# A change to a kernel

A Trainium2 kernel in raw Bass. Each change is traced through the code before it is run; then its result is given, and at the end why.

## The inputs

From the reference program:

~~~python
kernel_name = 'mk_adaln_ffn_d1_seqx_r8_1f7107'
~~~

The reference program's inputs, by name, type and shape:

~~~text
x: float32 [32, 32, 256]
itok_B_1_198: int32 [32]
L0_cond_weights: float32 [200, 32, 32]
L0_ffn_gate_w: float32 [256, 8]
L0_ffn_w1: float32 [8, 256, 1024]
L0_ffn_b1: float32 [8, 1024]
L0_ffn_w2: float32 [8, 1024, 256]
L0_ffn_b2: float32 [8, 256]
L0_ffn_wd: float32 [8, 256, 32]
L0_ffn_wu: float32 [8, 32, 256]
L0_ffn_sw1: float32 [256, 1024]
L0_ffn_sb1: float32 [1024]
L0_ffn_sw2: float32 [1024, 256]
L0_ffn_sb2: float32 [256]
L0_ffn_swd: float32 [256, 32]
L0_ffn_swu: float32 [32, 256]
~~~

## The kernel

This version passes the check below. Parts that the changes do not touch are left out, as marked.

~~~python
from contextlib import ExitStack
import concourse.bass as bass
from concourse import mybir
F32 = mybir.dt.float32
F32R = mybir.dt.float32r
BF16 = mybir.dt.bfloat16
I32 = mybir.dt.int32
U32 = mybir.dt.uint32
ALU = mybir.AluOpType
ACT = mybir.ActivationFunctionType
AX_X = mybir.AxisListType.X
P = 128
B, C, D = 32, 32, 256
T = B * C
NT = T // P
SPT = P // C
E, K = 8, 2
H = 4 * D
RANK = 32
CAP = int(T * 1.25 / E)
SLOTS = K * CAP
SHARED_SCALE = 0.2
KD = D // P
NF = H // P
HT = NF + 1
HALF = T // 2
HTILES = HALF // P
QUARTER = HALF // 2
QTILES = QUARTER // P
EARLY = HTILES + QTILES
LAST = E + 2
ROW = D + 4
VALUES = 5
ST = (SLOTS + P - 1) // P
ST_ROWS = [min(P, SLOTS - s * P) for s in range(ST)]
LEAST = K * T // E
TILES = [ST] * (E - 1) + [LEAST // P]
SCATTERS = sum(TILES)
CHUNKS = 4
LATE_LO = 1
FC = H // CHUNKS
# ... lines 42 to 50 stand in the diff
WARM_UP = 4
# ... lines 52 to 57 stand in the diff
N_BIAS = N_BIAS1 + N_SBIAS1
LOW = 3 * RANK
LOW_GATE = LOW + 2 * E
def build(nc, x, itok, cond_w, gate_w, w1, b1, w2, b2, wd, wu, sw1, sb1, sw2, sb2, swd, swu, out, slot_rows, cond_rows):
    with ExitStack() as ctx:
        def sb(name, shape, dt=F32):
            return ctx.enter_context(nc.sbuf_tensor(name, shape, dt))
        def bank(name):
            return ctx.enter_context(nc.psum_tensor(name, [P, 512], F32))
        def sem(name):
            return ctx.enter_context(nc.semaphore(name))
        hid_ps = [bank(f"hid_ps{i}") for i in range(3)]
        y_ps = [bank(f"y_ps{i}") for i in range(2)]
        turn_ps = [bank(f"turn_ps{i}") for i in range(2)]
        row_ps = bank("row_ps")
        ident = sb("ident", [P, P])
        before = sb("before", [P, P], BF16)
# ... lines 75 to 122 left out
        bias_rows = sb("bias_rows", [P, P])
        bias_t = sb("bias_t", [P, N_BIAS])
        less_high = sb("less_high", [P, 1])
        empty_row = sb("empty_row", [P, D])
# ... lines 127 to 133 stand in the diff
        xct_l = sb("xct_l", [P, KD, T], F32R)
        slot_in = [sb(f"slot_in{i}", [P, ST, D]) for i in range(2)]
        xs_h = sb("xs_h", [P, KD, SLOTS], F32R)
        xs_l = sb("xs_l", [P, KD, SLOTS], F32R)
        key_values = [sb(f"key_values{k}", [P, NT, VALUES, E * ST], BF16) for k in range(K)]
        low_gate_h, low_gate_l = [x[:, :, 0:LOW_GATE] for x in (xs_h, xs_l)]
# ... lines 140 to 142 left out
        y_row = sb("y_row", [P, ST, D])
        w1_raw = sb("w1_raw", [P, KD, H])
        wd_raw = sb("wd_raw", [P, KD, RANK])
        w2_raw = sb("w2_raw", [P, NF, D])
        wu_raw = sb("wu_raw", [P, D])
        w1_h = [sb(f"w1_h{i}", [P, KD, H], F32R) for i in range(2)]
        w1_l = [sb(f"w1_l{i}", [P, KD, H], F32R) for i in range(2)]
        wd_h = [sb(f"wd_h{i}", [P, KD, 3, RANK], F32R) for i in range(2)]
        wd_l = [sb(f"wd_l{i}", [P, KD, 3, RANK], F32R) for i in range(2)]
        w2_h = [sb(f"w2_h{i}", [P, NF, D], F32R) for i in range(2)]
# ... lines 153 to 160 stand in the diff
        low_s = sb("low_s", [P, HALF], F32R)
        low_last = xct_h[:, 0, 0:QUARTER]
        itok_in = sem("itok_in")
        x_loaded = [sem(f"x_loaded{h}") for h in range(2)]
# ... lines 165 to 170 left out
        cond_in = sem("cond_in")
        w1b_in = sem("w1b_in")
        slots_in = [sem(f"slots_in{i}") for i in range(2)]
        x_rows_out = [sem(f"x_rows_out{h}") for h in range(2)]
        spare_out = sem("spare_out")
        base_out = sem("base_out")
        combined = sem("combined")
# ... lines 178 to 195 stand in the diff
        gate_hi = sem("gate_hi")
        gate_lo = sem("gate_lo")
        logits_made = sem("logits_made")
        scores_copied = sem("scores_copied")
        bias_turned = sem("bias_turned")
        bias_ready = sem("bias_ready")
# ... lines 202 to 224 left out
        hid_made = sem("hid_made")
        hid_gelu = sem("hid_gelu")
# ... lines 227 to 240 left out
        slots_sided = sem("slots_sided")
        x_v = x.rearrange("b c f -> (b c) f").rearrange("(t p) f -> p t f", p=P)
        out_v = out[0:T, :].rearrange("(t p) f -> p t f", p=P)
# ... lines 244 to 267 stand in the diff
            if v > 0:
                return wd_h[par][:, :, :, :], wd_l[par][:, :, :, :]
            return [w[:, :, 0:LOW].rearrange("p k (g r) -> p k g r", g=3) for w in (low_gate_h, low_gate_l)]
        def made_count(u, j):
            if u == 1 and j == 0:
                return 2
            return hid_count(u, j) + (1 if u == 0 and j > 0 else 0)
        def hid_banks(u):
            if u == 0:
                six = [hid_ps[2], y_ps[1], y_ps[0], hid_ps[0], hid_ps[1], turn_ps[1]]
                return six + six[:HT - len(six)]
            if u == 1:
                return [row_ps] + [hid_ps[j % 3] for j in range(1, HT)]
            return turn_ps + hid_ps + turn_ps[:1] + hid_ps
        def hid_bank(u, j):
            return hid_banks(u)[j]
# ... lines 284 to 290 stand in the diff
        TURNED_AT = 2
        def y_before(v):
            return EARLY + sum(KD if e < ROWS_FROM else TILES[e] for e in range(v - 2))
        block = ctx.enter_context(nc.Block())
        @block.sync
        def _(sp):
            at_rank = {}
            def load_first(v):
                if v == 1:
                    sp.wait_ge(order_known, 1)
                if v <= E:
                    e = at_rank[v] = sp.value_load(order[0:1, v - 1:v], min_val=0, max_val=E - 1)
                if v <= E:
                    sp.wait_ge(wd_lo, v)
                    sp.dma_start(wd_raw[:, :, :], wd_v[e]).then_inc(wd_in, 16)
                sp.wait_ge(wu_lo, v)
                for g in range(3):
                    sp.dma_start(wu_raw[g * RANK:(g + 1) * RANK, :], wu[e] if v <= E else swu).then_inc(wu_in, 16)
                sp.dma_start(wu_raw[LOW:LOW + 2, :],
                             (b2[e] if v <= E else sb2).partition_broadcast(2)).then_inc(wu_in, 16)
                sp.wait_ge(w1_lo, v * CHUNKS)
                sp.dma_start(w1_raw[:, :, :], w1_v[e] if v <= E else sw1_v).then_inc(w1_in, 16)
            def load_second(v):
                sp.wait_ge(w2_lo, v * CHUNKS)
                sp.dma_start(w2_raw[:, :, :], w2_v[at_rank[v]] if v <= E else sw2_v).then_inc(w2_in, 16)
            sp.dma_start(itok_col[:, :], itok.rearrange("(b a) -> b a", a=1)).then_inc(itok_in, 16)
# ... lines 317 to 323 stand in the diff
            sp.dma_start(w2_raw[:, :, :], sw2_v).then_inc(w2_in, 16)
            for g in range(3):
                sp.dma_start(wu_raw[g * RANK:(g + 1) * RANK, :], swu).then_inc(wu_in, 16)
# ... lines 327 to 335 stand in the diff
            sp.dma_start(spare_v, empty_row[0:64, :].unsqueeze(1).to_broadcast([64, SLOTS // 64, D])).then_inc(spare_out, 16)
            sp.wait_ge(x_loaded[1], 16)
            sp.dma_start(out_v[:, EARLY:NT, :], x_in[:, EARLY:NT, :]).then_inc(base_out, 16)
            sp.wait_ge(base_done, HTILES)
            sp.dma_start(out_v[:, 0:HTILES, :], base[:, 0:HTILES, :]).then_inc(base_out, 16)
            load_first(2)
            load_second(2)
            sp.wait_ge(base_done, EARLY)
            sp.dma_start(out_v[:, HTILES:EARLY, :], base[:, HTILES:EARLY, :]).then_inc(base_out, 16)
# ... lines 345 to 347 left out
            sp.wait_ge(spare_out, 16)
            sp.wait_ge(combined, 16 * SCATTERS)
            sp.dma_start(base[:, EARLY:NT, :], out_v[:, EARLY:NT, :]).then_inc(sums_back, 16)
            for t in range(EARLY, NT):
                cols = slice(0, D if t < NT - 1 else P)
                sp.wait_ge(base_done, t + 1)
                sp.dma_start(out_v[:, t, cols], base[:, t, cols]).then_inc(base_out, 16)
            sp.wait_ge(base_out, 16 * (4 + QTILES))
        @block.gpsimd
        def _(pool):
            pool.memset(ident[:, :], 0.0).then_inc(ident_made, 1)
# ... lines 359 to 363 left out
            pool.indirect_dma_start(
                out=cond_g[:, :], out_offset=None, in_=cond_v,
                in_offset=bass.IndirectOffsetOnAxis(ap=itok_col[:, 0:1].bitcast(U32), axis=0)).then_inc(cond_in, 16)
# ... lines 367 to 388 left out
            def wd_hi_part(v, par):
                if v >= 2:
                    pool.wait_ge(hid_made, hid_before(v))
# ... lines 392 to 399 left out
            def gather(e, par):
                if e >= 2:
                    pool.wait_ge(slots_turned, (e - 1) * KD)
                for s in range(TILES[e]):
                    n = ST_ROWS[s]
                    pool.indirect_dma_start(
                        out=slot_in[par][0:n, s, :], out_offset=None, in_=x_rows,
                        in_offset=bass.IndirectOffsetOnAxis(ap=slot_src[0:n, e, s:s + 1].bitcast(U32),
                                                            axis=0)).then_inc(slots_in[par], 16)
            def combine(e, par):
# ... lines 410 to 412 left out
                for i, s in enumerate(rows_tiles(e) if e >= ROWS_FROM else range(ST)):
# ... lines 414 to 416 left out
                    pool.indirect_dma_start(
                        out=out, out_offset=bass.IndirectOffsetOnAxis(ap=slot_tok[0:n, e, s:s + 1].bitcast(U32), axis=0),
                        in_=y_row[0:n, s, :], in_offset=None,
# ... lines 420 to 431 stand in the diff
                                 w2_raw[:, c * FT:(c + 1) * FT, :]).then_inc(w2_hi, 1)
            wu_hi_part(0, 0)
            ranks = [0]
            def rank(ins):
                ranks[0] += 1
                ins.then_inc(ranking, 1)
                pool.wait_ge(ranking, ranks[0])
            def rank_experts():
# ... lines 440 to 443 left out
                rank(pool.tensor_tensor(tie[:, :], tie[:, :], col_of[:, 0, :], ALU.subtract))
                rank(pool.tensor_tensor(is_more[:, :, :], tie[:, :].unsqueeze(1).to_broadcast([P, E, E]),
                                        tie[:, :].unsqueeze(2).to_broadcast([P, E, E]), ALU.subtract))
# ... lines 447 to 450 left out
                rank(pool.tensor_tensor(has_rank[:, :, :], rank_at[:, :].unsqueeze(1).to_broadcast([P, E, E]),
                                        row_of[:, :, :], ALU.subtract))
# ... lines 453 to 458 left out
                for i, s in enumerate(STEPS_AT):
                    ins = pool.tensor_scalar(steps_down[:, i, :], rank_at[:, :], float(s), float(STEP), ALU.is_ge, ALU.mult)
                ins.then_inc(rank_ready, 1)
            rank_experts()
            wd_hi_part(1, 1)
# ... lines 464 to 470 stand in the diff
            def period(e, par):
                if e + 2 < E:
                    gather(e + 2, par)
# ... lines 474 to 484 left out
        @block.scalar
        def _(act):
            act.dma_start(bias_rows[0:N_BIAS1, :], b1.rearrange("e (t p) -> (e t) p", p=P)).then_inc(biases_in, 16)
            act.dma_start(bias_rows[N_BIAS1:N_BIAS1 + N_SBIAS1, :],
                          sb1.rearrange("(t p) -> t p", p=P)).then_inc(biases_in, 16)
            def w1_chunk(v, par, c):
                if c == 0:
                    act.wait_ge(w1_in, 16 * (v + 1))
                act.activation(w1_h[par][:, :, c * FC:(c + 1) * FC], w1_raw[:, :, c * FC:(c + 1) * FC],
                               ACT.Copy).then_inc(w1_hi, 1)
            def w2_chunk(v, par, c):
# ... lines 496 to 499 left out
                act.activation(w2_h[par][:, c * FT:(c + 1) * FT, :], w2_raw[:, c * FT:(c + 1) * FT, :],
                               ACT.Copy).then_inc(w2_hi, 1)
            act.wait_ge(warm_set, 1)
# ... lines 503 to 534 stand in the diff
                    act.wait_ge(y_made, HTILES)
                if u == 0 and j < 3:
                    pass
                else:
                    act.wait_ge(hid_split, hid_count(u, j) - 3)
                src = hid_bank(u, j)
                if j == 0:
                    act.activation(gelu_f[2 * RANK:3 * RANK, 0, 0:n], src[2 * RANK:3 * RANK, 0:n], ACT.Gelu)
                    act.activation(low_s[0:LOW, 0:n], src[0:LOW, 0:n], ACT.Gelu).then_inc(hid_gelu, 1)
                else:
                    act.activation(gelu_f[:, j % 3, 0:n], src[:, 0:n], ACT.Gelu, bias=bias(j - 1))
                    act.activation(hid_h[:, j - 1, 0:n], src[:, 0:n], ACT.Gelu, bias=bias(j - 1)).then_inc(hid_gelu, 1)
            def slots_hi_part():
                for k in range(KD):
                    act.activation(xs_h[:, k, :], turn_ps[k][:, 0:SLOTS], ACT.Copy).then_inc(slots_hi, 1)
            shared_bias = lambda f: bias_t[:, N_BIAS1 + f:N_BIAS1 + f + 1]
# ... lines 551 to 571 stand in the diff
                gelu_tile(1, j, QUARTER, shared_bias)
            for c in range(CHUNKS):
                w1_chunk(1, 1, c)
            for c in range(CHUNKS):
# ... lines 576 to 579 left out
            def period(e, par):
# ... lines 581 to 583 left out
                for c in range(CHUNKS):
                    w1_chunk(e + 2, par, c)
# ... lines 586 to 588 left out
                for c in range(CHUNKS):
                    w2_chunk(e + 2, par, c)
                for m in range(KD if e < ROWS_FROM else 0):
                    act.wait_ge(y_made, y_before(e + 2) + (m + 1))
                    act.activation(y_t[:, m, :], y_ps[m][:, 0:SLOTS], ACT.Copy).then_inc(y_copied, 1)
# ... lines 594 to 597 left out
            act.wait_ge(base_done, NT + 1)
            act.dma_start(out_v[:, NT - 1, P:D], base[:, NT - 1, P:D]).then_inc(base_out, 16)
        @block.vector
# ... lines 601 to 607 stand in the diff
            dve.memset(less_high[RANK:2 * RANK, :], -1.0)
            dve.memset(less_high[LOW:LOW + 1, :], -1.0)
            dve.memset(low_s[LOW:LOW + 2, :].bitcast(F32), 1.0).then_inc(low_ready, 1)
            def w1_chunk(c, par, v):
                dve.wait_ge(w1_hi, v * CHUNKS + c + 1)
                cols = slice(c * FC, (c + 1) * FC)
                dve.tensor_tensor(w1_l[par][:, :, cols], w1_raw[:, :, cols], w1_h[par][:, :, cols].bitcast(F32),
                                  ALU.subtract).then_inc(w1_lo, 1)
            def w2_chunk(c, par, v):
                dve.wait_ge(w2_hi, v * CHUNKS + c + 1)
                rows = slice(c * FT, (c + 1) * FT)
                dve.tensor_tensor(w2_l[par][:, rows, :], w2_raw[:, rows, :], w2_h[par][:, rows, :].bitcast(F32),
                                  ALU.subtract).then_inc(w2_lo, 1)
            def wd_part(par, v):
                dve.wait_ge(wd_hi, v + 1)
                hi, lo = wd_pair(v, par)
                dve.tensor_tensor(lo, wd_raw[:, :, :].unsqueeze(2).to_broadcast([P, KD, 3, RANK]), hi.bitcast(F32),
                                  ALU.subtract).then_inc(wd_lo, 1)
# ... lines 626 to 630 left out
            def split_tile(u, j, n):
                dve.wait_ge(hid_gelu, hid_count(u, j))
                if j == 0:
                    lo = slice(2 * RANK, 3 * RANK)
                    dve.tensor_tensor(low_s[lo, 0:n], gelu_f[lo, 0, 0:n], low_s[lo, 0:n].bitcast(F32),
                                      ALU.subtract).then_inc(hid_split, 1)
                else:
                    dve.tensor_tensor(hid_l[:, j - 1, 0:n], gelu_f[:, j % 3, 0:n], hid_h[:, j - 1, 0:n].bitcast(F32),
                                      ALU.subtract).then_inc(hid_split, 1)
# ... lines 640 to 648 stand in the diff
            dve.tensor_tensor(low_gate_h[:, :, LOW + E:LOW_GATE], gate_raw[:, :, :],
                              low_gate_h[:, :, LOW:LOW + E].bitcast(F32), ALU.subtract).then_inc(gate_lo, 1)
            wd_part(0, 0)
# ... lines 652 to 671 stand in the diff
                ins.then_inc(route, 1)
                dve.wait_ge(route, steps[0])
            def over_e(ap):
                return ap.unsqueeze(2).to_broadcast([P, NT, E])
            dve.wait_ge(logits_made, 1)
            step(dve.tensor_reduce(logits[:, :, :], turn_ps[0][:, 0:NT * 2 * E].rearrange(
# ... lines 678 to 690 left out
            def centre():
                dve.tensor_tensor(expd[:, :, 0:E], logits[:, :, :], over_e(top[0][:, :]), ALU.subtract)
                dve.tensor_tensor(expd[:, :, E], top[1][:, :], top[0][:, :], ALU.subtract).then_inc(centred, 1)
# ... lines 694 to 725 left out
            def key_tokens():
# ... lines 727 to 734 left out
                for k in range(K):
                    ins = dve.tensor_tensor(keyed[:, :, k, :, :], picked[:, :, k, :].unsqueeze(3).to_broadcast([P, NT, E, ST]),
                                            in_tile[:, :, k, :].unsqueeze(2).to_broadcast([P, NT, E, ST]), ALU.mult)
                step(ins)
            def value_tokens():
# ... lines 740 to 743 left out
                                      values[:, :, k, :].unsqueeze(3).to_broadcast([P, NT, VALUES, E * ST]),
                                      ALU.mult).then_inc(keyed_made, 1)
                step(dve.tensor_tensor(used_by[:, :], used[:, 0, :], used[:, 1, :], ALU.add))
# ... lines 747 to 753 stand in the diff
                    1).to_broadcast([P, n, NF, E]), has_rank[:, ranks, :].unsqueeze(2).to_broadcast([P, n, NF, E]),
                    ALU.mult).then_inc(bias_picked, 1)
                dve.wait_ge(bias_picked, 1 + (ranks.start > 0))
                dve.tensor_reduce(bias_s[:, ranks, :], picks[:, ranks, :, :], AX_X, ALU.add).then_inc(bias_sorted, 1)
            def side_data():
                dve.wait_ge(map_made, 1)
                turned = turn_ps[1][:, 0:VALUES * E * ST].rearrange("p (v e s) -> p v e s", v=VALUES, e=E)
# ... lines 761 to 775 left out
            def shared_row(t):
                dve.wait_ge(y_made, t + 1)
                dve.scalar_tensor_tensor(out=base[:, t, :], in0=y_ps[t % 2][:, 0:D], scalar=SHARED_SCALE,
                                         in1=x_in[:, t, :], op0=ALU.mult, op1=ALU.add).then_inc(base_done, 1)
            def slots_lo_part(e):
                for k in range(KD):
                    dve.wait_ge(slots_hi, e * KD + (k + 1))
                    dve.tensor_tensor(xs_l[:, k, :], turn_ps[k][:, 0:SLOTS], xs_h[:, k, :].bitcast(F32),
                                      ALU.subtract).then_inc(slots_lo, 1)
            def weigh_rows(e, par):
# ... lines 786 to 788 left out
                for s in range(ST):
                    n = ST_ROWS[s]
                    dve.wait_ge(y_turned, e * ST + (1 if s == 0 else ST))
                    src = y_ps[0][0:n, 0:D] if s == 0 else row_ps[0:n, (s - 1) * D:s * D]
                    dve.tensor_scalar(y_row[0:n, s, :], src, slot_w[0:n, e, s:s + 1], None,
                                      ALU.mult).then_inc(y_weighted, 1)
            def weigh_made(e):
                dve.wait_ge(combined, e * (16 * ST))
                dve.wait_ge(slots_sided, 1)
                for i, s in enumerate(rows_tiles(e)):
                    n = ST_ROWS[s]
                    dve.wait_ge(y_made, y_before(e + 2) + (i + 1))
# ... lines 801 to 809 stand in the diff
            split_tile(0, 3, HALF)
            centre()
            split_tile(0, 4, HALF)
            split_tile(0, 5, HALF)
            wu_part(0, 0)
            for j in range(6, HT):
                split_tile(0, j, HALF)
# ... lines 817 to 830 left out
            for j in range(HT):
                split_tile(1, j, QUARTER)
# ... lines 833 to 845 left out
            def low_of_last():
                dve.wait_ge(low_last_gelu, 1)
                lo = slice(2 * RANK, LOW)
                dve.tensor_tensor(low_last[lo, :], base[lo, NT - 1, :], low_last[lo, :].bitcast(F32),
                                  ALU.subtract).then_inc(low_last_made, 1)
                dve.memset(low_last[LOW:P, :].bitcast(F32), 0.0).then_inc(low_ready, 1)
                dve.wait_ge(low_ready, 3)
                dve.memset(low_last[LOW:LOW + 2, :].bitcast(F32), 1.0).then_inc(low_last_made, 1)
# ... lines 854 to 882 left out
            def last_row(t):
                dve.wait_ge(y_made, y_before(LAST) + (t - EARLY + 1))
                dve.wait_ge(sums_back, 16)
                for cols in [slice(0, D)] if t < NT - 1 else [slice(k * P, (k + 1) * P) for k in range(KD)]:
                    dve.scalar_tensor_tensor(out=base[:, t, cols], in0=y_ps[t % 2][:, cols], scalar=SHARED_SCALE,
                                             in1=base[:, t, cols], op0=ALU.mult, op1=ALU.add).then_inc(base_done, 1)
            weigh_made(E - 1)
            for j in range(1, HT):
                split_tile(LAST, j, QUARTER)
                if j == 2:
                    w2_chunk(CHUNKS - 1, 1, E + 1)
            for t in range(EARLY, NT):
                last_row(t)
        @block.tensor
        def _(pe):
            def three(out_ap, l_h, l_l, r_h, r_l, start, stop):
                pe.matmul(out_ap, l_h, r_h, start=start, stop=False)
                pe.matmul(out_ap, l_h, r_l, start=False, stop=False)
                return pe.matmul(out_ap, l_l, r_h, start=False, stop=stop)
            pe.wait_ge(consts, 1)
            with pe.Fori(0, WARM_UP) as _:
                for _ in range(10):
                    pe.matmul(y_ps[0][:, 0:P], ones[:, :], ones[:, :], start=True, stop=True)
            pe.wait_ge(ident_made, 2)
            pe.wait_ge(cond_in, 16)
            for d in range(TURN_D, C):
# ... lines 909 to 944 stand in the diff
                w = K * E
                for s in range(NT, 0, -1):
                    pe.matmul(turn_ps[0][:, s * w:(NT + 1) * w], ones[:, :], flat[:, 0:(NT + 1 - s) * w],
                              start=(s == NT), stop=False, skip_group_check=True)
# ... lines 949 to 972 stand in the diff
                    ins = three(dst, l_h, l_l, x_h[:, k, cols], x_l[:, k, cols], k == 0, k == KD - 1)
                ins.then_inc(hid_made, 1)
            def shared_out(h, t, midway=lambda: None):
                n = h * HTILES + t
# ... lines 977 to 981 left out
                elif n == 0:
                    pe.wait_ge(hid_gelu, hid_count(0, HT - 1))
                dst = y_ps[n % 2][:, 0:D]
                cols = slice(t * P, (t + 1) * P)
                pe.matmul(dst, low_s[:, cols], wu_s[0][:, :], start=True, stop=False)
                for f in range(NF):
                    if n == 0 and f % FT == 0:
                        pe.wait_ge(w2_lo, f // FT + 1)
                    if f == NF // 2:
# ... lines 991 to 993 left out
                    ins = three(dst, hid_h[:, f, cols], hid_l[:, f, cols], w2_h[0][:, f, :], w2_l[0][:, f, :],
                                False, f == NF - 1)
                ins.then_inc(y_made, 1)
            def expert_out(e, m, par, size):
                v = e + 1
                if m == 0:
                    pe.wait_ge(w2_lo, v * CHUNKS + CHUNKS)
# ... lines 1001 to 1005 left out
                dst = y_ps[m][:, 0:size]
                cols = slice(m * P, (m + 1) * P)
                pe.wait_ge(hid_split, hid_count(e + 2, 0))
                pe.matmul(dst, wu_s[par][:, cols], low_s[:, 0:size], start=True, stop=False)
                for f in range(NF):
                    if m == 0:
                        pe.wait_ge(hid_split, hid_count(e + 2, f + 1))
                    ins = three(dst, w2_h[par][:, f, cols], w2_l[par][:, f, cols], hid_h[:, f, 0:size],
                                hid_l[:, f, 0:size], False, f == NF - 1)
                ins.then_inc(y_made, 1)
            def rows_out(e, par, size):
                v = e + 1
                pe.wait_ge(w2_lo, v * CHUNKS + CHUNKS)
                pe.wait_ge(wu_lo, v + 1)
                pe.wait_ge(y_weighted, e * ST)
                pe.wait_ge(hid_split, hid_count(e + 2, 0))
                tiles = [s for s in rows_tiles(e) if size > s * P]
                for s in tiles:
                    n = min(P, size - s * P)
                    dst = rows_bank[s][0:n, 0:D]
                    cols = slice(s * P, s * P + n)
                    pe.matmul(dst, low_s[:, cols], wu_s[par][:, :], start=True, stop=False)
                    for f in range(NF):
                        if s == tiles[0]:
                            pe.wait_ge(hid_split, hid_count(e + 2, f + 1))
                        ins = three(dst, hid_h[:, f, cols], hid_l[:, f, cols], w2_h[par][:, f, :], w2_l[par][:, f, :],
                                    False, f == NF - 1)
                    ins.then_inc(y_made, 1 + (TILES[e] - len(tiles) if s == tiles[0] else 0))
            def turn_slots(e, par, tiles):
# ... lines 1035 to 1040 left out
                for k in range(KD):
                    if e > 0:
                        pe.wait_ge(hid_gelu, hid_count(e + 1, max(j for j in range(HT) if hid_bank(e + 1, j) is turn_ps[k])))
                    for s in range(tiles):
                        ins = pe.transpose(turn_ps[k][:, s * P:(s + 1) * P], slot_in[par][:, s, k * P:(k + 1) * P],
                                           ident[:, :])
                    ins.then_inc(slots_turned, 1)
            def turn_results(e):
# ... lines 1049 to 1051 left out
                for m in range(KD):
                    if m > 0:
                        pe.wait_ge(y_copied, e * KD + (m + 1))
                    for s in range(ST):
                        n = ST_ROWS[s]
                        dst = (y_ps[0][0:n, m * P:(m + 1) * P] if s == 0
                               else row_ps[0:n, (s - 1) * D + m * P:(s - 1) * D + (m + 1) * P])
                        ins = pe.transpose(dst, y_t[:, m, s * P:s * P + n], ident[:, :])
                        if m == KD - 1:
                            ins.then_inc(y_turned, 1)
            def map_slots():
                pe.wait_ge(keyed_made, K)
                for k in range(K):
                    pe.wait_ge(at_place_made, k + 1)
                    for t in range(NT):
                        ins = pe.matmul(turn_ps[1][:, 0:VALUES * E * ST], at_place[:, t, k, :],
                                        key_values[k][:, t, :, :].rearrange("p v g -> p (v g)"),
                                        start=(k == 0 and t == 0), stop=(k == K - 1 and t == NT - 1))
                ins.then_inc(map_made, 1)
            half_cols = [slice(h * HALF, (h + 1) * HALF) for h in range(2)]
            first_cols = [slice(0, HALF), slice(HALF, HALF + QUARTER)]
            hidden(0, 0, 0, 0, xct_h, xct_l, half_cols[0], HALF)
            hidden(1, 0, 0, 0, xct_h, xct_l, half_cols[1], HALF)
# ... lines 1075 to 1084 stand in the diff
                    if h == 0 and j == COUNT_AT:
# ... lines 1086 to 1094 stand in the diff
                else:
                    shared_out(h, 0)
                    shared_out(h, 1, lambda: turn_slots(0, 0, ST))
            def last_quarter():
                for j in range(1, HT):
                    hidden(LAST, j, 1, E + 1, xct_h, xct_l, slice(HALF + QUARTER, T), QUARTER)
                pe.wait_ge(w2_lo, (E + 2) * CHUNKS)
# ... lines 1102 to 1104 left out
                for t in range(QTILES):
                    dst = y_ps[(EARLY + t) % 2][:, 0:D]
                    cols = slice(t * P, (t + 1) * P)
                    pe.matmul(dst, low_last[:, cols], wu_s[1][:, :], start=True, stop=False)
                    for f in range(NF):
                        if t == 0:
                            pe.wait_ge(hid_split, hid_count(LAST, f + 1))
                        ins = three(dst, hid_h[:, f, cols], hid_l[:, f, cols], w2_h[1][:, f, :], w2_l[1][:, f, :],
                                    False, f == NF - 1)
                    ins.then_inc(y_made, 1)
            def experts(sizes):
                for e, size in enumerate(sizes):
# ... lines 1117 to 1154 left out
~~~

## The check

Each version is built for the chip and then run in the instruction-level simulator with its race detector on. The run must end, and the outputs must be finite and agree with the reference within bounds. A version can fail by a data race, a semaphore race, a deadlock, NaN or inf, wrong values, a read of memory that it has not written, or a refusal by the build. The simulator fills memory that was never written with NaN and refuses most reads of bytes that still belong to an earlier tile.

## Change 1, to the kernel above

~~~diff
--- before.py
+++ after.py
@@ -42,9 +42,8 @@
 FT = NF // CHUNKS
 FEW = 2 * P + P // 4
 STEP = P // 8
-COUNT_AT = 4
+COUNT_AT = 5
 MAP_AT = 2
-TOKENS_AFTER = (3, 4, 5, 6)
 ROWS_FROM = E // 2
 STEPS_AT = (2, 4)
 SIZES = [FEW - STEP * sum(r >= s for s in STEPS_AT) for r in range(E)]
@@ -52,6 +51,8 @@
 WARM_ON = 20
 TURN_D = C // 2
 ON_ACT, ON_POOL = (3, 2), (1, 0)
+SPREAD_ON_ACT = (3,)
+ROWS_ON_ACT, ROWS_ON_DVE = (0, 1), (2, 3)
 OUT_OF_REACH = -1.0e30
 PAST_END = float(1 << 20)
 N_BIAS1, N_SBIAS1 = E * NF, NF
@@ -127,7 +128,7 @@
         warm_act = sb("warm_act", [P, 1])
         x_in = sb("x_in", [P, NT, D])
         cond_g = sb("cond_g", [B, C * C])
-        cond_diag = sb("cond_diag", [P, NT, P])
+        cond_b = sb("cond_b", [P, NT, C])
         token_row = sb("token_row", [P, NT, D])
         base = sb("base", [P, NT, D])
         xct_h = sb("xct_h", [P, KD, T], F32R)
@@ -153,8 +154,8 @@
         w2_l = [sb(f"w2_l{i}", [P, NF, D], F32R) for i in range(2)]
         wu_s = [sb(f"wu_s{i}", [P, D], F32R) for i in range(2)]
         gelu_f = sb("gelu_f", [P, 3, HALF])
-        scores = token_row[0:2 * E, :, :].rearrange("p t f -> p (t f)")[:, 0:T]
-        xct_f = base[:, :, :].rearrange("p t f -> p (t f)").rearrange("p (k n) -> p k n", k=KD)
+        scores = base[0:2 * E, :, :].rearrange("p t f -> p (t f)")[:, 0:T]
+        picks = base[:, 0:2, :].rearrange("p t f -> p (t f)")[:, 0:E * NF * E].rearrange("p (r f e) -> p r f e", r=E, f=NF)
         cond_t = gelu_f[0:C, :, :].rearrange("p r n -> p (r n)")[:, 0:C * B]
         hid_h = sb("hid_h", [P, NF, HALF], F32R)
         hid_l = sb("hid_l", [P, NF, HALF], F32R)
@@ -178,18 +179,17 @@
         consts = sem("consts")
         ident_made = sem("ident_made")
         empty_made = sem("empty_made")
-        diag_zero = sem("diag_zero")
         cond_turned = sem("cond_turned")
         cond_spread = sem("cond_spread")
-        diag_dve = sem("diag_dve")
-        diag_act = sem("diag_act")
-        diag_pool = sem("diag_pool")
+        blocks_dve = sem("blocks_dve")
+        blocks_act = sem("blocks_act")
+        blocks_pool = sem("blocks_pool")
+        tokens_made = sem("tokens_made")
+        rows_by_act = sem("rows_by_act")
+        rows_by_dve = sem("rows_by_dve")
         xct_made = sem("xct_made")
         xct_hi = sem("xct_hi")
         xct_lo = sem("xct_lo")
-        xct_kept = sem("xct_kept")
-        rows_made = sem("rows_made")
-        rows_copied = sem("rows_copied")
         rows_zero = sem("rows_zero")
         warm_set = sem("warm_set")
         low_ready = sem("low_ready")
@@ -244,24 +244,30 @@
         spare_v = out[T:T + SLOTS, :].rearrange("(p j) f -> p j f", p=64)
         cond_v = cond_w.rearrange("s c d -> s (c d)")
         cond_dc = cond_g[:, :].rearrange("b (c d) -> b d c", c=C)
-        diag_v = cond_t.rearrange("c (d t g) -> c g t d", d=C, g=SPT)
+        block_v = cond_t.rearrange("c (d t g) -> c g t d", d=C, g=SPT)
         sw1_v = sw1.rearrange("(k p) f -> p k f", p=P)
         swd_v = swd.rearrange("(k p) r -> p k r", p=P)
         sw2_v = sw2.rearrange("(t p) f -> p t f", p=P)
         x_rows = slot_rows.rearrange("a b -> (a b)")[0:T * D].rearrange("(t f) -> t f", f=D)
-        x_rows_v = x_rows.rearrange("(t p) f -> p t f", p=P)
+        x_rows_v = x_rows.rearrange("(t g c) f -> t c g f", g=SPT, c=C)
         w1_v = w1.rearrange("e (k p) f -> e p k f", p=P)
         w2_v = w2.rearrange("e (t p) f -> e p t f", p=P)
         wd_v = wd.rearrange("e (k p) r -> e p k r", p=P)
         def hid_count(u, j):
             return u * HT + (j + 1) - (1 if u == LAST else 0)
-        def diag_part(h, g):
-            t = slice(h * HTILES, (h + 1) * HTILES)
-            return cond_diag[g * C:(g + 1) * C, t, g * C:g * C + TURN_D], diag_v[:, g, t, 0:TURN_D]
-        def spread_part(h, g):
-            t = slice(h * HTILES, (h + 1) * HTILES)
+        def turned_part(g):
+            return cond_b[g * C:(g + 1) * C, :, 0:TURN_D], block_v[:, g, :, 0:TURN_D]
+        def spread_part(g):
             spread = y_ps[1][0:C, :].rearrange("c (d t g) -> c g t d", t=NT, g=SPT)
-            return cond_diag[g * C:(g + 1) * C, t, g * C + TURN_D:(g + 1) * C], spread[:, g, t, :]
+            return cond_b[g * C:(g + 1) * C, :, TURN_D:C], spread[:, g, :, :]
+        tokens_ps = [hid_ps[2], y_ps[0], row_ps, turn_ps[1]]
+        def row_part(h, g):
+            return token_row[:, h * SPT + g, :], tokens_ps[g][:, h * D:(h + 1) * D]
+        xct_ps = [[hid_ps[0], hid_ps[1]], [turn_ps[0], y_ps[1]]]
+        def in_order(ap):
+            return ap[:, :].rearrange("p (g t c) -> p t g c", g=SPT, t=HTILES)
+        def half_tiles(ap):
+            return ap.rearrange("p (t g c) -> p t g c", t=HTILES, g=SPT)
         def hid_before(v):
             return v * HT
         def wd_pair(v, par):
@@ -284,7 +290,6 @@
         def held_by(u, j):
             tiles = [i for i in range(1 if u == LAST else 0, j) if hid_banks(u)[i] is hid_banks(u)[j]]
             return tiles[-1] if tiles else None
-        token_bank = [hid_bank(0, j) for j in TOKENS_AFTER]
         rows_bank = [y_ps[0], y_ps[1], row_ps]
         def rows_tiles(e):
             return [ST - 1] * (TILES[e] == ST) + list(range(ST - 1))
@@ -317,7 +322,7 @@
             sp.dma_start(x_in[:, 0:HTILES, :], x_v[:, 0:HTILES, :]).then_inc(x_loaded[0], 16)
             sp.dma_start(gate_raw[:, :, :], gate_w.rearrange("(k p) e -> p k e", p=P)).then_inc(gate_in, 16)
             sp.dma_start(wd_raw[:, :, :], swd_v).then_inc(wd_in, 16)
-            sp.wait_ge(cond_in, 16)
+            sp.wait_ge(x_loaded[0], 16)
             sp.dma_start(x_in[:, HTILES:NT, :], x_v[:, HTILES:NT, :]).then_inc(x_loaded[1], 16)
             sp.dma_start(w1_raw[:, :, 0:H // 2], sw1_v[:, :, 0:H // 2]).then_inc(w1_in, 16)
             sp.dma_start(w1_raw[:, :, H // 2:H], sw1_v[:, :, H // 2:H]).then_inc(w1b_in, 16)
@@ -327,9 +332,11 @@
             sp.wait_ge(rows_zero, 1)
             sp.dma_start(wu_raw[LOW:LOW + 2, :], sb2.partition_broadcast(2)).then_inc(wu_in, 16)
             for h in range(2):
-                sp.wait_ge(rows_copied, (h + 1) * NT // 4)
-                half = slice(h * HTILES, (h + 1) * HTILES)
-                sp.dma_start(x_rows_v[:, half, :], token_row[:, half, :]).then_inc(x_rows_out[h], 16)
+                sp.wait_ge(rows_by_act, (h + 1) * len(ROWS_ON_ACT))
+                sp.wait_ge(rows_by_dve, (h + 1) * len(ROWS_ON_DVE))
+                for t in range(HTILES):
+                    sp.dma_start(x_rows_v[h * HTILES + t], token_row[t * C:(t + 1) * C, h * SPT:(h + 1) * SPT, :]).then_inc(
+                        x_rows_out[h], 16)
             load_first(1)
             load_second(1)
             sp.wait_ge(empty_made, 1)
@@ -420,12 +427,10 @@
                         compute_op=ALU.add).then_inc(combined, 16)
             wd_hi_part(0, 0)
             pool.wait_ge(wd_hi, 1)
-            pool.wait_ge(diag_zero, 1)
             pool.wait_ge(cond_turned, 1)
-            for h in range(2):
-                for i, g in enumerate(ON_POOL):
-                    pool.tensor_copy(*diag_part(h, g)).then_inc(diag_pool, 1)
-                    pool.wait_ge(diag_pool, h * len(ON_POOL) + i + 1)
+            for g in ON_POOL:
+                pool.tensor_copy(*turned_part(g)).then_inc(blocks_pool, 1)
+            pool.wait_ge(blocks_pool, len(ON_POOL))
             pool.wait_ge(w2_in, 16)
             for c in range(CHUNKS):
                 pool.tensor_copy(w2_h[0][:, c * FT:(c + 1) * FT, :],
@@ -464,7 +469,7 @@
             wu_hi_part(1, 1)
             pool.wait_ge(sources_known, 1)
             for h in range(2):
-                pool.wait_ge(x_rows_out[h], 16)
+                pool.wait_ge(x_rows_out[h], 16 * HTILES)
             gather(0, 0)
             pool.wait_ge(slots_in[0], 16 * ST)
             gather(1, 1)
@@ -503,32 +508,37 @@
             act.activation(warm_act[:, :], warm_act[:, :], ACT.Gelu)
             act.wait_ge(gate_in, 16)
             act.activation(low_gate_h[:, :, LOW:LOW + E], gate_raw[:, :, :], ACT.Copy).then_inc(gate_hi, 1)
-            act.wait_ge(diag_zero, 1)
             act.wait_ge(cond_turned, 1)
-            for h in range(2):
-                for g in ON_ACT:
-                    act.activation(*diag_part(h, g), ACT.Copy).then_inc(diag_act, 1)
+            for g in ON_ACT:
+                act.activation(*turned_part(g), ACT.Copy).then_inc(blocks_act, 1)
+            act.wait_ge(cond_spread, 1)
+            for g in SPREAD_ON_ACT:
+                act.activation(*spread_part(g), ACT.Copy).then_inc(blocks_act, 1)
             act.wait_ge(bias_turned, 1)
-            act.activation(bias_t[:, :], row_ps[:, 0:N_BIAS], ACT.Copy).then_inc(bias_ready, 1)
+            act.activation(bias_t[:, :], hid_ps[0][:, 0:N_BIAS], ACT.Copy).then_inc(bias_ready, 1)
+            def copy_rows(h):
+                act.wait_ge(tokens_made, h + 1)
+                for g in ROWS_ON_ACT:
+                    act.activation(*row_part(h, g), ACT.Copy).then_inc(rows_by_act, 1)
             def xct_hi_half(h):
                 for k in range(KD):
                     act.wait_ge(xct_made, h * KD + k + 1)
-                    src = hid_ps[k] if h == 0 else turn_ps[k]
-                    act.activation(xct_h[:, k, h * HALF:(h + 1) * HALF], src[:, :], ACT.Copy).then_inc(xct_hi, 1)
-            def copy_rows(b):
-                act.wait_ge(rows_made, b + 1)
-                act.activation(token_row[:, 2 * b:2 * b + 2, :],
-                               token_bank[b][:, :].rearrange("p (t f) -> p t f", t=2), ACT.Copy).then_inc(rows_copied, 1)
-            def keep_xct(h):
-                for k in range(KD):
-                    act.wait_ge(xct_lo, h * KD + k + 1)
-                    src = hid_ps[k] if h == 0 else turn_ps[k]
-                    act.activation(xct_f[:, k, h * HALF:(h + 1) * HALF], src[:, :], ACT.Copy).then_inc(xct_kept, 1)
+                    act.activation(half_tiles(xct_h[:, k, h * HALF:(h + 1) * HALF]), in_order(xct_ps[h][k]),
+                                   ACT.Copy).then_inc(xct_hi, 1)
+            def copy_scores(h):
+                act.wait_ge(hid_made, made_count(h, 0))
+                act.activation(scores[:, h * HALF:(h + 1) * HALF], hid_bank(h, 0)[LOW:LOW_GATE, :],
+                               ACT.Copy).then_inc(scores_copied, 1)
+            copy_rows(0)
+            copy_rows(1)
             xct_hi_half(0)
             xct_hi_half(1)
             for c in range(CHUNKS // 2):
                 w1_chunk(0, 0, c)
-            keep_xct(1)
+            copy_scores(0)
+            act.wait_ge(w1b_in, 16)
+            w1_chunk(0, 0, CHUNKS // 2)
+            copy_scores(1)
             def gelu_tile(u, j, n, bias):
                 act.wait_ge(hid_made, made_count(u, j))
                 if u == 1 and j == 0:
@@ -551,21 +561,15 @@
             for j in range(HT):
                 gelu_tile(0, j, HALF, shared_bias)
                 if j == 0:
-                    keep_xct(0)
-                    act.wait_ge(w1b_in, 16)
-                if j < CHUNKS // 2:
-                    w1_chunk(0, 0, CHUNKS // 2 + j)
+                    w1_chunk(0, 0, CHUNKS - 1)
                 if j == COUNT_AT:
                     act.wait_ge(pos_made, 1)
                     act.activation(used_raw[:, :, :], turn_ps[0][:, NT * K * E:(NT + 1) * K * E].rearrange(
                         "p (k e) -> p k e", k=K), ACT.Copy).then_inc(used_copied, 1)
-            for b in range(NT // 2):
-                copy_rows(b)
             act.wait_ge(centred, 1)
             act.activation(expd[:, :, :], expd[:, :, :], ACT.Exp).then_inc(expd_made, 1)
             act.activation(warm_act[:, :], warm_act[:, :], ACT.Gelu)
             last_cols = slice(QUARTER, 2 * QUARTER)
-            act.wait_ge(rows_made, NT // 2)
             act.activation(base[2 * RANK:LOW, NT - 1, :], row_ps[2 * RANK:LOW, last_cols], ACT.Gelu)
             act.activation(low_last[0:LOW, :], row_ps[0:LOW, last_cols], ACT.Gelu).then_inc(low_last_gelu, 1)
             for j in range(HT):
@@ -601,7 +605,6 @@
         def _(dve):
             dve.memset(warm_act[:, :], 0.0).then_inc(warm_set, 1)
             dve.memset(wu_raw[LOW:P, :], 0.0).then_inc(rows_zero, 1)
-            dve.memset(cond_diag[:, :, :], 0.0).then_inc(diag_zero, 1)
             dve.memset(less_high[:, :], 0.0)
             dve.memset(low_s[LOW:P, :].bitcast(F32), 0.0).then_inc(low_ready, 1)
             dve.wait_ge(low_ready, 1)
@@ -640,9 +643,13 @@
             dve.wait_ge(cond_in, 16)
             dve.transpose(cond_t[:, 0:TURN_D * B], cond_dc[:, 0:TURN_D, :]).then_inc(cond_turned, 1)
             dve.wait_ge(cond_spread, 1)
+            for g in range(SPT):
+                if g not in SPREAD_ON_ACT:
+                    dve.tensor_copy(*spread_part(g)).then_inc(blocks_dve, 1)
             for h in range(2):
-                for g in range(SPT):
-                    dve.tensor_copy(*spread_part(h, g)).then_inc(diag_dve, 1)
+                dve.wait_ge(tokens_made, h + 1)
+                for g in ROWS_ON_DVE:
+                    dve.tensor_copy(*row_part(h, g)).then_inc(rows_by_dve, 1)
             dve.wait_ge(gate_in, 16)
             dve.wait_ge(gate_hi, 1)
             dve.memset(low_gate_l[:, :, LOW:LOW_GATE].bitcast(F32), 0.0)
@@ -652,20 +659,13 @@
             def xct_lo_half(h):
                 for k in range(KD):
                     dve.wait_ge(xct_hi, h * KD + k + 1)
-                    src = hid_ps[k] if h == 0 else turn_ps[k]
                     cols = slice(h * HALF, (h + 1) * HALF)
-                    dve.tensor_tensor(xct_l[:, k, cols], src[:, :], xct_h[:, k, cols].bitcast(F32),
-                                      ALU.subtract).then_inc(xct_lo, 1)
-            def copy_scores(h):
-                dve.wait_ge(hid_made, made_count(h, 0))
-                dve.tensor_copy(scores[:, h * HALF:(h + 1) * HALF], hid_bank(h, 0)[LOW:LOW_GATE, :]).then_inc(scores_copied, 1)
+                    dve.tensor_tensor(half_tiles(xct_l[:, k, cols]), in_order(xct_ps[h][k]),
+                                      half_tiles(xct_h[:, k, cols].bitcast(F32)), ALU.subtract).then_inc(xct_lo, 1)
             xct_lo_half(0)
             xct_lo_half(1)
-            w1_chunk(0, 0, 0)
-            copy_scores(0)
-            copy_scores(1)
-            w1_chunk(1, 0, 0)
-            split_tile(0, 0, HALF)
+            for c in range(CHUNKS - 1):
+                w1_chunk(c, 0, 0)
             steps = [0]
             def step(ins):
                 steps[0] += 1
@@ -747,7 +747,6 @@
                 for i in range(len(STEPS_AT)):
                     step(dve.tensor_tensor(used_by[:, :], used_by[:, :], steps_down[:, i, :], ALU.add))
                 dve.tensor_reduce(most_used[:, :], used_by[:, :], AX_X, ALU.max).then_inc(used_known, 1)
-            picks = cond_diag[:, :, :].rearrange("p t n -> p (t n)")[:, 0:E * NF * E].rearrange("p (r f e) -> p r f e", r=E, f=NF)
             def sort_biases(ranks):
                 n = ranks.stop - ranks.start
                 dve.tensor_tensor(picks[:, ranks, :, :], bias_t[:, 0:N_BIAS1].rearrange("p (e f) -> p f e", e=E).unsqueeze(
@@ -801,9 +800,9 @@
                     dve.tensor_scalar(y_row[0:n, s, :], rows_bank[s][0:n, 0:D], slot_w[0:n, e, s:s + 1], None,
                                       ALU.mult).then_inc(y_weighted, 1)
             choose(0)
+            split_tile(0, 0, HALF)
             choose(1)
             dve.engine_nop().then_inc(chosen_made, 1)
-            w1_chunk(2, 0, 0)
             split_tile(0, 1, HALF)
             split_tile(0, 2, HALF)
             w1_chunk(3, 0, 0)
@@ -909,36 +908,36 @@
                 ins = pe.transpose(y_ps[1][0:C, (d - TURN_D) * B:(d - TURN_D + 1) * B], cond_dc[:, d, :], ident[0:B, 0:B])
             ins.then_inc(cond_spread, 1)
             pe.wait_ge(biases_in, 32)
-            pe.transpose(row_ps[:, 0:N_BIAS], bias_rows[0:N_BIAS, :], ident[0:N_BIAS, 0:N_BIAS]).then_inc(bias_turned, 1)
+            pe.transpose(hid_ps[0][:, 0:N_BIAS], bias_rows[0:N_BIAS, :], ident[0:N_BIAS, 0:N_BIAS]).then_inc(bias_turned, 1)
             for _ in range(WARM_ON):
                 pe.matmul(y_ps[0][:, 0:P], ones[:, :], ones[:, :], start=True, stop=True)
+            pe.wait_ge(blocks_dve, SPT - len(SPREAD_ON_ACT))
+            pe.wait_ge(blocks_act, len(ON_ACT) + len(SPREAD_ON_ACT))
+            pe.wait_ge(blocks_pool, len(ON_POOL))
             for h in range(2):
-                pe.wait_ge(diag_dve, (h + 1) * SPT)
-                pe.wait_ge(diag_act, (h + 1) * len(ON_ACT))
-                pe.wait_ge(diag_pool, (h + 1) * len(ON_POOL))
                 pe.wait_ge(x_loaded[h], 16)
+                for t in range(HTILES):
+                    for g in range(SPT):
+                        block = slice(g * C, (g + 1) * C)
+                        ins = pe.matmul(tokens_ps[g][t * C:(t + 1) * C, h * D:(h + 1) * D],
+                                        cond_b[block, h * HTILES + t, :], x_in[block, h * HTILES + t, :],
+                                        start=True, stop=True)
+                ins.then_inc(tokens_made, 1)
+            pe.wait_ge(bias_ready, 1)
+            for h in range(2):
+                pe.wait_ge(rows_by_act, (h + 1) * len(ROWS_ON_ACT))
+                pe.wait_ge(rows_by_dve, (h + 1) * len(ROWS_ON_DVE))
                 for k in range(KD):
-                    dst = hid_ps[k] if h == 0 else turn_ps[k]
-                    for t in range(HTILES):
-                        ins = pe.matmul(dst[:, t * P:(t + 1) * P], x_in[:, h * HTILES + t, k * P:(k + 1) * P],
-                                        cond_diag[:, h * HTILES + t, :], start=True, stop=True)
+                    for g in range(SPT):
+                        ins = pe.transpose(xct_ps[h][k][:, g * P:(g + 1) * P],
+                                           token_row[:, h * SPT + g, k * P:(k + 1) * P], ident[:, :])
                     ins.then_inc(xct_made, 1)
-            def make_rows(b):
-                pe.wait_ge(xct_kept, 2 * KD)
-                pe.wait_ge(hid_gelu, hid_count(0, TOKENS_AFTER[b]))
-                for t in (2 * b, 2 * b + 1):
-                    for k in range(KD):
-                        ins = pe.transpose(token_bank[b][:, (t % 2) * D + k * P:(t % 2) * D + (k + 1) * P],
-                                           xct_f[:, k, t * P:(t + 1) * P], ident[:, :])
-                ins.then_inc(rows_made, 1)
             def gate_tokens():
                 pe.wait_ge(scores_copied, 2)
-                pe.wait_ge(xct_kept, 1)
                 for t in range(NT):
                     ins = pe.transpose(turn_ps[0][:, t * 2 * E:(t + 1) * 2 * E], scores[:, t * P:(t + 1) * P],
                                        ident[0:2 * E, 0:2 * E])
                 ins.then_inc(logits_made, 1)
-            pe.wait_ge(bias_ready, 1)
             def count_before():
                 pe.wait_ge(chosen_made, 1)
                 flat = chosen[:, :, :, :].rearrange("p t k e -> p (t k e)")
@@ -949,24 +948,32 @@
                 ins = pe.matmul(turn_ps[0][:, 0:NT * w], before[:, :], flat, start=False, stop=True,
                                 skip_group_check=True)
                 ins.then_inc(pos_made, 1)
+            def shared_low(h, x_h, x_l, cols, n):
+                pe.wait_ge(gate_lo, 1)
+                dst = hid_bank(h, 0)[0:LOW_GATE, 0:n]
+                for k in range(KD):
+                    pe.wait_ge(xct_hi, h * KD + k + 1)
+                    pe.matmul(dst, low_gate_h[:, k, :], x_h[:, k, cols], start=(k == 0), stop=False)
+                    pe.matmul(dst, low_gate_l[:, k, :], x_h[:, k, cols], start=False, stop=False)
+                for k in range(KD):
+                    pe.wait_ge(xct_lo, h * KD + k + 1)
+                    ins = pe.matmul(dst, low_gate_h[:, k, :], x_l[:, k, cols], start=False, stop=(k == KD - 1))
+                ins.then_inc(hid_made, 1)
             def hidden(u, j, par, v, x_h, x_l, cols, n):
                 if j > 0 and (j - 1) % FT == 0:
                     pe.wait_ge(w1_lo, v * CHUNKS + ((j - 1) // FT + 1))
                 if j == 0:
                     pe.wait_ge(wd_lo, v + 1)
                 if u < 2 and j == 0:
-                    pe.wait_ge(gate_lo, 1)
-                    pe.wait_ge(xct_lo, (u + 1) * KD)
+                    return shared_low(u, x_h, x_l, cols, n)
                 elif held_by(u, j) is not None:
                     pe.wait_ge(hid_gelu, hid_count(u, held_by(u, j)))
                 elif u == 1:
                     pe.wait_ge(hid_gelu, hid_count(0, HT - 1))
-                m = P if j > 0 else LOW if u > 1 else LOW_GATE
+                m = P if j > 0 else LOW
                 dst = hid_bank(u, j)[0:m, 0:n]
                 for k in range(KD):
-                    if j == 0 and u < 2:
-                        l_h, l_l = low_gate_h[:, k, :], low_gate_l[:, k, :]
-                    elif j == 0:
+                    if j == 0:
                         l_h, l_l = (w[:, k, :, :].rearrange("p g r -> p (g r)") for w in (wd_h[par], wd_l[par]))
                     else:
                         l_h, l_l = (w[:, k, (j - 1) * P:j * P] for w in (w1_h[par], w1_l[par]))
@@ -1075,10 +1082,6 @@
             for h in range(2):
                 cols = first_cols[h]
                 for j in range(1, HT):
-                    if h == 1 and j == 1:
-                        pe.wait_ge(rows_copied, NT // 2)
-                    if h == 0 and 3 <= j < 3 + KD:
-                        pe.wait_ge(xct_kept, KD + j - 2)
                     hidden(h, j, 0, 0, xct_h, xct_l, cols, cols.stop - cols.start)
                     if h == 0 and j == 1:
                         gate_tokens()
@@ -1086,9 +1089,6 @@
                         count_before()
                     if h == 1 and j == MAP_AT:
                         map_slots()
-                if h == 0:
-                    for b in range(NT // 2):
-                        make_rows(b)
                 if h == 0:
                     for t in range(HTILES):
                         shared_out(h, t)
~~~

### Trace

1. Hunks in order.
- Constants: `COUNT_AT` 4→5, `TOKENS_AFTER` removed, `SPREAD_ON_ACT`, `ROWS_ON_ACT` and `ROWS_ON_DVE` added.
- Buffers: `cond_diag` [128,8,128] becomes `cond_b` [128,8,32]. `scores` and `picks` move into `base`. `xct_f` goes.
- Semaphores: diag_*, xct_kept and rows_* are replaced by blocks_*, tokens_made and rows_by_*.
- Views: `block_v`, `x_rows_v`, `tokens_ps`, `row_part`, `xct_ps`, `in_order`, `half_tiles`.
- SP: second x load gated by `x_loaded[0]`; eight row DMAs.
- Pool: two block copies, gather wait 64.
- ACT: blocks, bias from `hid_ps[0]`, row copies, xct high halves, scores.
- DVE: spread copies, row copies, lows, chunk and split order.
- PE: token matmuls, transposes, `shared_low`, removed waits.

2. Is `cond_b` fully written? Columns 0:16 come from ACT for g=3,2 and Pool for g=1,0. Columns 16:32 come from ACT for g=3 and DVE for g=0,1,2. Counts are ACT 3, DVE 3, Pool 2, and PE waits for exactly 3, 3, 2. Without the zero fill no byte is left unwritten. The spread view is 16·8·4 = 512 columns, so the shapes [32,8,16] agree.

3. Is the token product the same? Previously x was stationary and the diagonal moved, giving features by tokens. Now `cond_b[block,...]` is stationary [32,32] and `x_in[block,...]` moves [32,256], so out[d,f] is the same sum over c. The input starts at partition 32g and the output at 32t. The Trainium skill's TensorE page allows tile positions 0/32/64/96, and each row tile g has its own bank (`hid_ps[2]`, `y_ps[0]`, `row_ps`, `turn_ps[1]`). Two row tiles therefore never meet in one bank.

4. Token order. Partition t·32+c of `token_row[:, h*4+g, :]` holds token tile h·4+t, group g, row c. The DMA source [32,4,256] matches `x_rows_v[h*HTILES+t]` as (c,g,f). After the transpose, bank column g·128+t·32+c is viewed by `in_order` as (t,g,c), and `half_tiles` names columns (t,g,c). First (0,0,0), middle (2,1,5) → 128+64+5, and last (3,3,31) → 511 all land right.

5. Row DMAs: four per h, each +16, total 64. The pool's `wait_ge(x_rows_out[h], 16 * HTILES)` is 64. The h=1 copies write slots 4..7 while the h=0 DMAs read slots 0..3: disjoint.

6. Do the h=0 row copies conflict with the h=1 matmuls? PE runs h=0: 16 matmuls into columns 0:256 of the four token banks, then `ins.then_inc(tokens_made, 1)`. It goes on to h=1 after only `pe.wait_ge(x_loaded[h], 16)`. Those matmuls write columns 256:512 of the same four banks, at all four quadrants. At `tokens_made` = 1, ACT reads `tokens_ps[0][:, 0:D]` and then `tokens_ps[1]`; DVE reads banks 2 and 3. The waits on `rows_by_act` and `rows_by_dve` stand only after both h passes. Bytes are disjoint, but bank and quadrant are equal. The PSUM page of the Trainium skill says a TensorE write beside a ScalarE or VectorE read there raises a collision even on disjoint columns, and that guarding must be by bank × quadrant. No printed line orders the pair. `x_loaded[1]` is issued right after `x_loaded[0]` lands, and PE also waits for the condition blocks first, so the second load may well be present already.

7. A second same-bank pair: ACT's `spread_part(3)` and DVE's `spread_part(0..2)` both read `y_ps[1][0:32]` after `cond_spread`. That is read against read in quadrant 0, again unordered. The same page counts it as a collision.

8. `xct_ps` banks. `hid_ps[0]` held the biases; `pe.wait_ge(bias_ready, 1)` closes that. `y_ps[1]` held the spread; the block waits close it. `turn_ps[0]` is new there. `hidden(0,1)` writes `y_ps[1]`, but `shared_low(1)` has already waited `xct_lo` 4, which implies ACT's reads. `gate_tokens` on `turn_ps[0]` is covered likewise. `hidden(0,0)` in `hid_ps[2]` and `hidden(1,0)` in `row_ps` follow rows_by_* = 4.

9. `shared_low`: hh and lh for k=0,1, then h·xl for k=0,1; start only at the first matmul and stop at the last. The three products match `three`. `gate_lo` and `wd_lo` are still waited for. Increments make `hid_made` 1 and 2, as `made_count` expects.

10. Deadlock walk. ACT makes w1 chunks 0,1, copies scores at `hid_made` 1, makes chunk 2, then copies scores at 2. DVE waits w1_hi 1,2,3 after its xct lows, so `shared_low` is not blocked. PE at j=5 needs w1_lo 3, supplied before routing. At `COUNT_AT` 5 PE waits `chosen_made`; DVE needs logits and the gelu of tile 0. ACT gelu of tile 5 needs hid_split 3, reached through split 2, which precedes chunk 3. PE at j=7 needs w1_lo 4, after split 2; ACT made chunk 3 after gelu 0. No cycle.

11. `base` aliases. Scores take columns 0:1024, tiles 0..3; the low-part gelu writes tile 7, so the dropped `rows_made` wait is not needed. `picks` takes 512 columns, tiles 0 and 1, after DVE waited `logits_made`. The calls of `sort_biases` relative to `shared_row(0)` stand in left-out lines; that is not decided here.

12. Removed `rows_copied` wait: `hidden(1,1)` waits for gelu of (0,8), and `shared_out` n=0 does too. `cond_t` in `gelu_f` is read by Pool before `blocks_pool`, which precedes every `hid_made`. Both hold.

13. Weighing: arithmetic, counts and deadlock checks close. The open fault is step 6, with step 7 earlier in time but milder, being read against read. Overlap in step 6 is possible on nearly every schedule. Whether disjoint columns are reported depends on bank-level checking. The forecast is a PSUM bank conflict at the token banks, with real doubt.

Verdict before the run: it fails with a data race (chance of passing: 46 in 100).

### Result

The version failed with a data race.

~~~text
PsumBankConflict: PSUM bank conflict (core 0): Activation READ(y_ps1) and the earlier DVE READ(y_ps1) both use PSUM bank 4, partitions 0-31, and nothing orders them: the earlier instruction is DVE instruction #11 and engine Activation is only synchronized with DVE instructions through #8.
Prior Instruction I-1260 : DVE TensorCopy out=[dt.float32@cond_b_set+16400:[[256, 32], [32, 8], [1, 16]]] in=[dt.float32@y_ps1_set+2:[[512, 32], [4, 8], [32, 16]]]  update:S[blocks_dve]++1
Current Instruction I-673 : ACT Activation wait:S[cond_spread]>=1 out=[dt.float32@cond_b_set+24592:[[256, 32], [32, 8], [1, 16]]] in=[dt.float32@y_ps1_set+3:[[512, 32], [4, 8], [32, 16]], 0, 1, 0] func=ActivationFunctionType.Copy  update:S[blocks_act]++1
~~~

## Trying a fix

Step 7 found it: Activation's read at `y_ps1` +3 is `spread_part(3)`, the DVE read at +2 `spread_part(2)`, ordered only through `cond_spread`. ACT must wait for all three `blocks_dve`. Step 6's pair likewise needs PE to wait for the h=0 row copies.

~~~diff
--- before.py
+++ after.py
@@ -513,4 +513,5 @@
                 act.activation(*turned_part(g), ACT.Copy).then_inc(blocks_act, 1)
             act.wait_ge(cond_spread, 1)
+            act.wait_ge(blocks_dve, SPT - len(SPREAD_ON_ACT))
             for g in SPREAD_ON_ACT:
                 act.activation(*spread_part(g), ACT.Copy).then_inc(blocks_act, 1)
@@ -917,4 +918,7 @@
             for h in range(2):
                 pe.wait_ge(x_loaded[h], 16)
+                if h > 0:
+                    pe.wait_ge(rows_by_act, h * len(ROWS_ON_ACT))
+                    pe.wait_ge(rows_by_dve, h * len(ROWS_ON_DVE))
                 for t in range(HTILES):
                     for g in range(SPT):
~~~

ACT reads `y_ps[1]` only after three DVE copies, and PE starts the second token half only after two row copies on each engine. Those copies need only `tokens_made` 1, and the DVE spread needs nothing from ACT's spread, so no cycle forms. The remaining risk is a fault the first one hid: the `picks` alias in `base` beside left-out calls, or a wait the change dropped. That leaves moderate confidence. Chance of passing: 72 in 100.

The patched version failed with a data race.

~~~text
RaceCondition: Single-core race (core 0)
WRITE(base) without proper synchronization with prior op READ(base) that updates base_out to 32, but this WRITE only waited on base_out >= 0. The prior op is SDMA packets on HWDGE queue of SP (qSPDynamicHW) engines 0,1,2,3,4,5,6,7,8,9,10,11,12,13,14,15 (#29 on engine 0).
Prior Instruction I-116 :  SP DMACopy wait:S[base_done]>=4 out=[dt.float32@out_rows_set:[[256, 128], [32768, 4], [1, 256]]] in=[dt.float32@base_set:[[2048, 128], [256, 4], [1, 256]]] queue=qSPDynamicHW mode=Copy oob_is_err=True cce_op=AluOpType.bypass single_packet=False ant_dge_precooked=True  update:S[base_out]+=16
Current Instruction I-1437 : DVE TensorTensor out=[dt.float32@base_set:[[2048, 128], [1, 64]]] in=[dt.float32@bias_t_set:[[72, 128], [1, 8], [8, 8]], dt.float32@has_rank_set:[[64, 128], [8, 1], [0, 8], [1, 8]]] op=AluOpType.mult  update:S[bias_picked]++1
~~~

### A second try, on top of the first

The first fault is gone, and another that it hid now shows. The DVE `tensor_tensor` of `sort_biases` writes 64 columns of `base` from column 0, rank 0 of `picks`, while SP's DMA of `base[:, 0:HTILES, :]` to `out_v` still reads four tiles. That DMA waits `base_done` 4 and raises `base_out` to 32; the DVE has waited for no count of it. The line that sets it off is the move of `picks` from `cond_diag` into `base`, left undecided in step 11. A DVE wait would order the pair but stall the DVE on an output copy. `picks` needs bytes of its own: 8·8·8 = 512 fp32, 2048 bytes per partition. Shrinking `cond_diag` to `cond_b` freed 4096 − 1024 = 3072, so a separate tensor fits.

~~~diff
--- before.py
+++ after.py
@@ -156,5 +156,5 @@
         gelu_f = sb("gelu_f", [P, 3, HALF])
         scores = base[0:2 * E, :, :].rearrange("p t f -> p (t f)")[:, 0:T]
-        picks = base[:, 0:2, :].rearrange("p t f -> p (t f)")[:, 0:E * NF * E].rearrange("p (r f e) -> p r f e", r=E, f=NF)
+        picks = sb("picks", [P, E, NF, E])
         cond_t = gelu_f[0:C, :, :].rearrange("p r n -> p (r n)")[:, 0:C * B]
         hid_h = sb("hid_h", [P, NF, HALF], F32R)
~~~

With its own tensor, `picks` shares no byte with the rows of `base` that SP sends out, and its only printed users are the DVE's product and reduction, ordered by `bias_picked`. SBUF use stays 1024 bytes per partition below the original kernel's. `scores` stays in `base`, read by PE before the first `y_made`. What remains is a later fault that this run, stopped at its first, did not reach. Chance of passing: 84 in 100.

The patched version passed the check.

The pass confirms that both reported pairs are now ordered or apart; the patched version was not run on a chip. The patch cures both. "Ordered only through `cond_spread`" is false: that semaphore orders each engine after PE. The patch gives up two overlaps and 2048 bytes per partition; letting DVE copy g = 3, with the PE's counts changed to match, would also order the first pair. The calls of `sort_biases` stand in left-out lines, so that its write can come while the output DMA reads is known from the message alone.

## Why change 1 failed

The rule is bank and partition group between two engines, reads included, as the PSUM page of the Trainium skill has it; differing columns do not help, nor does a wait that both engines make on a third. The kernel before the change gave every `spread_part` copy to DVE.

For the second fault the rule is that an engine may overwrite a DMA's source when its write is ordered after that DMA's completion count, by its own wait or through another engine's. Before the change `picks` stood in `cond_diag`, from which no printed DMA reads.

On a chip, that page measures ACT and DVE reads overlapping in one bank and quadrant as `PSUM_COLLISION` with mostly wrong data; this kernel's overlap was not run.

The trace in hindsight. Step 7 named the exact pair, so the cause was reached, though ranked second.

Step 13, which calls step 7 "milder, being read against read", is false there: the PSUM page gives read against read the same error, with wrong data returned.

Step 13, "The forecast is a PSUM bank conflict at the token banks", is false for this run: the pair reported is in `y_ps[1]`. Its doubt on "disjoint columns" is settled for that pair: the checker objects to reads of different columns.

Step 6's pair was not reported. By the same rule it likely conflicts. The patched version orders it, but no run tested those waits alone.

Step 11 left `picks` open against `shared_row`, and the second run found a fault at that alias. The reader that mattered was the SP output DMA of `base`, which the step did not weigh; the wait on `logits_made` that it names does not cover that DMA.

To carry over. When copies out of one PSUM tile are divided between ACT and DVE, check that a wait orders the two engines against each other for each bank and 32-partition quadrant. A shared wait on the producer, disjoint columns or read-only access does not order them. When scratch data moves into a buffer that a DMA sends out, check that no scratch write can come between the writing of the data to be sent and that DMA's completion.
